# A change to a kernel

A Trainium2 kernel in raw Bass. Each change is traced through the code before it is run; then its result is given, and at the end why.

## The inputs

From the reference program:

~~~python
kernel_name = 'mk_rec_standalone_d1_rec_r8_9dac78'
~~~

The reference program's inputs, by name, type and shape:

~~~text
r_cont_feats: float32 [2048, 13]
r_cat_feats: int32 [2048, 26]
L0_rec_bias: float32 [1]
L0_rec_cat_t1: float32 [26, 12500]
L0_rec_cat_t2: float32 [26, 12500, 64]
L0_rec_cont_t1: float32 [13]
L0_rec_cont_t2: float32 [13, 64]
L0_rec_W1: float32 [2496, 1024]
L0_rec_b1: float32 [1024]
L0_rec_g1: float32 [1024]
L0_rec_be1: float32 [1024]
L0_rec_W2: float32 [1024, 512]
L0_rec_b2: float32 [512]
L0_rec_g2: float32 [512]
L0_rec_be2: float32 [512]
L0_rec_W3: float32 [512, 1]
L0_rec_b3: float32 [1]
~~~

## The kernel

This version passes the check below. Parts that the changes do not touch are left out, as marked.

~~~python
from contextlib import ExitStack
import concourse.bass as bass
from concourse import mybir
BATCH, CAT, CONT, VOCAB, DIM = 2048, 26, 13, 12500, 64
H1, H2 = 1024, 512
P = 128
EPS = 1e-5
TILES = BATCH // P
BT = 2
BLOCKS = TILES // BT
BC = BT * P
KT = CAT // 2
ROW = DIM + 1
PAIR = 2 * ROW
GROUPS = [(0, 4), (4, 8), (8, KT)]
C1 = H1 // P
C2 = H2 // P
ACC_BANKS = C1 * BC // 512
XT = 4
TP = 3
CONT_KT = -(-CONT // 2)
NB2 = 512
N2 = BATCH // NB2
EMPTY = 1
NORM_PARTS = [(0, 2), (2, C1)]
FM_STEPS = 8
PAR = 3 * C1 + 4 * C2 + 2
def build(nc, table, cat, cont_t, cont_tab, cont_diag, w1, w2, params, out):
    f32, f32r = mybir.dt.float32, mybir.dt.float32r
    i32, bf16 = mybir.dt.int32, mybir.dt.bfloat16
    ACT, ALU, AX = mybir.ActivationFunctionType, mybir.AluOpType, mybir.AxisListType
    ds = bass.ds
    base = -(-nc.sbuf_base // 32) * 32
    cursor = [base]
    def place(name, shape, dtype, size=4):
        n = size
        for d in shape[1:]:
            n *= d
        t = nc.alloc_sbuf_tensor_at(name, shape, dtype, offset=cursor[0])
        cursor[0] += -(-n // 32) * 32
        assert cursor[0] <= nc.sbuf_usable_end, (name, cursor[0])
        return t
    w1hi_at = cursor[0]
    w1hi = place("w1hi", [P, KT, H1], f32r)
    w1lo_at = cursor[0]
    w1lo = place("w1lo", [P, KT, H1], f32r)
    h1 = place("h1", [P, C1, BATCH], f32)
    emb = place("emb", [P, BT, KT * PAIR], f32)
    xhi = place("xhi", [P, XT, BC], f32r)
    xlo = place("xlo", [P, XT, BC], f32r)
    m_sb = place("m_sb", [CONT, H1], f32)
    cont_sb = place("cont_sb", [CONT, BC], f32)
    cont_sq = place("cont_sq", [CONT, BC], f32)
    ctab = place("ctab", [CONT, ROW], f32)
    ctab_sq = place("ctab_sq", [CONT, DIM], f32)
# ... lines 56 to 60 left out
    ident = place("ident", [P, P], f32)
    par = place("par", [P, PAR], f32)
# ... lines 63 to 75 left out
    stats1 = place("stats1", [P, C1, BLOCKS, 6], f32)
    mv1 = place("mv1", [P, C1, 2], f32)
    bn1 = place("bn1", [P, 5, C1], f32)
# ... lines 79 to 82 left out
    hhi = nc.alloc_sbuf_tensor_at("hhi", [P, C1, NB2], f32r, offset=w1hi_at + 4 * kt_bytes)
    hlo = nc.alloc_sbuf_tensor_at("hlo", [P, C1, NB2], f32r, offset=w1lo_at + 8 * kt_bytes)
    hfull = nc.alloc_sbuf_tensor_at("hfull", [P, 2, NB2], f32, offset=w1hi_at + 8 * kt_bytes)
# ... lines 86 to 89 left out
    fm = place("fm", [P, TILES], f32)
    stats2 = place("stats2", [P, C2, N2, 6], f32)
    mv2 = place("mv2", [P, C2, 2], f32)
    bn2 = place("bn2", [P, 5, C2], f32)
    zsum = place("zsum", [P, TILES], f32)
    prob = place("prob", [P, TILES, 2], f32)
    zpart = place("zpart", [P, TILES], f32)
    W2RAW_KT, W2LO_KT = 3, 7
    raw = h1[:, :, :].rearrange("p c (s n) -> p (c s) n", n=H1)
    RAW_SLOTS = C1 * BATCH // H1
    def raw_slot(k):
        return CONT_KT + k if k < RAW_SLOTS - CONT_KT else k - (RAW_SLOTS - CONT_KT)
    STD, RSTD, SCALE, MEAN_SCALE, SHIFT = range(5)
    b1, g1, be1 = (par[:, i * C1:(i + 1) * C1] for i in range(3))
    b2, g2, be2, w3 = (par[:, 3 * C1 + i * C2:3 * C1 + (i + 1) * C2] for i in range(4))
    bias_col, b3_col = par[:, PAR - 2:PAR - 1], par[:, PAR - 1:PAR]
    with ExitStack() as ctx:
        bank = [ctx.enter_context(nc.psum_tensor(f"bank{i}", [P, 512], f32)) for i in range(8)]
        acc = [bank[c * BC // 512][:, c * BC % 512:c * BC % 512 + BC] for c in range(C1)]
        tp = [bank[ACC_BANKS + i][:, 0:BC] for i in range(TP)]
        misc = bank[7][:, 0:BT * 128].rearrange("p (j c) -> p j c", j=BT)
        def sem(name):
            return ctx.enter_context(nc.semaphore(name))
        idx_in, par_in, diag_in, ctab_in = sem("idx_in"), sem("par_in"), sem("diag_in"), sem("ctab_in")
        wc_in = sem("wc_in")
        raw_in = [sem(f"raw_in{k}") for k in range(KT)]
        cont_in = sem("cont_in")
        off_made, ident_zero, ident_made = sem("off_made"), sem("ident_zero"), sem("ident_made")
        idx_step = sem("idx_step")
        idx_ready = [sem(f"idx_ready{g}") for g in range(len(GROUPS))]
        gathered = [sem(f"gathered{k}") for k in range(KT)]
        group_open = sem("group_open")
        m_done, m_ready = sem("m_done"), sem("m_ready")
        cnorm_ready, cont_sq_ready, cont_used = sem("cnorm_ready"), sem("cont_sq_ready"), sem("cont_used")
        w1hi_ready, w1_ready = sem("w1hi_ready"), sem("w1_ready")
        transposed, xhi_ready = sem("transposed"), sem("xhi_ready")
        split_done = [sem(f"split_done{s}") for s in range(TP)]
        x_used = [sem(f"x_used{s}") for s in range(XT)]
        acc_full = sem("acc_full")
# ... lines 129 to 133 left out
        stats1_done, mean1_ready = sem("stats1_done"), sem("mean1_ready")
        std1_ready, norm1_ready = sem("std1_ready"), sem("norm1_ready")
# ... lines 136 to 138 left out
        h_high, h_full, h_split = sem("h_high"), sem("h_full"), sem("h_split")
        h_used = [sem(f"h_used{k}") for k in range(C1 - 1)]
        acc2_full, acc2_free = sem("acc2_full"), sem("acc2_free")
        stats2_done, mean2_ready = sem("stats2_done"), sem("mean2_ready")
        std2_ready, norm2_ready = sem("std2_ready"), sem("norm2_ready")
        fin_step = sem("fin_step")
        out2_ready, u_ready = sem("out2_ready"), sem("u_ready")
        z_transposed, z_ready, prob_ready, neg_ready = (
            sem("z_transposed"), sem("z_ready"), sem("prob_ready"), sem("neg_ready"))
        out_done = sem("out_done")
        TP_USES = [len(range(s, KT, TP)) for s in range(TP)]
        X_USES = [len(range(s, KT - 1, XT)) for s in range(XT)]
        def bank2(n, m):
            return bank[(n + 1) % 2 * C2 + m][:, :]
        W2HI_AT = {8: (0, 1), 9: (2, 3), 10: (4, 5), 11: (6, 7)}
# ... lines 154 to 156 left out
        def _(sp):
# ... lines 158 to 163 left out
            for k in range(KT):
                if k == RAW_SLOTS - CONT_KT:
                    sp.wait_ge(m_done, 1)
                sp.dma_start(raw[:, raw_slot(k), :], w1[k * P:(k + 1) * P, :]).then_inc(raw_in[k], 16)
            with sp.Fori(0, BLOCKS) as b:
                sp.wait_ge(cont_used, b + EMPTY)
                sp.dma_start(cont_sb[:, :], cont_t[:, ds(b * BC, BC)]).then_inc(cont_in, 16)
            s = W2RAW_KT % XT
            sp.wait_ge(x_used[s], X_USES[s] * (BLOCKS - 1) + W2RAW_KT // XT + 1 + EMPTY)
            for k in range(C1):
                sp.dma_start(w2raw[:, k, :], w2[k * P:(k + 1) * P, :]).then_inc(w2_in, 16)
            sp.wait_ge(neg_ready, 1)
            sp.wait_ge(prob_ready, 1)
# ... lines 177 to 202 left out
        def _(act):
            act.dma_start(diag[:, :], cont_diag).then_inc(diag_in, 16)
            act.dma_start(ctab[:, :], cont_tab).then_inc(ctab_in, 16)
            act.dma_start(par[:, :], params).then_inc(par_in, 16)
            for free in (*squared, *acc_free):
                act.sem_inc(free, EMPTY)
            act.wait_ge(ctab_in, 16)
            nc.scalar.activation(ctab_sq[:, :], ctab[:, 0:DIM], ACT.Square,
                                 accum_out=cnorm[:, :]).then_inc(cnorm_ready, 1)
            for k in range(KT):
                act.wait_ge(raw_in[k], 16)
                nc.scalar.activation(w1hi[:, k, :], raw[:, raw_slot(k), :], ACT.Copy).then_inc(w1hi_ready, 1)
                if k == 3:
                    act.wait_ge(m_done, 1)
                    for half in range(2):
                        nc.scalar.activation(m_sb[:, half * 512:(half + 1) * 512], bank[half][0:CONT, :],
                                             ACT.Copy).then_inc(m_ready, 1)
            act.wait_ge(par_in, 16)
            def x_high(b, k):
                s = k % XT
                act.wait_ge(transposed, b * KT + (k + 1))
                if k == 0:
                    act.wait_ge(acc_full, ACC_BANKS * b + EMPTY)
                else:
                    act.wait_ge(x_used[s], X_USES[s] * b + (k // XT + EMPTY))
                nc.scalar.activation(xhi[:, s, :], tp[k % TP], ACT.Copy).then_inc(xhi_ready, 1)
            def square(b, g):
                k0, k1 = GROUPS[g]
                for j in range(BT):
                    rows = emb[:, j, :].rearrange("p (k c) -> p k c", c=PAIR)[:, k0:k1, 1:1 + P]
                    if j:
                        act.wait_ge(squared[g], BT * b + (j + EMPTY))
                    elif g:
                        act.wait_ge(squared[g - 1], BT * b + (BT + EMPTY))
                    else:
                        act.wait_ge(squared[-1], BT * b + EMPTY)
                    nc.scalar.activation(
                        junk[:, 0:(k1 - k0) * P].rearrange("p (k c) -> p k c", c=P), rows, ACT.Square,
                        accum_out=esq[:, ds(b * BT + j, 1), g]).then_inc(squared[g], 1)
            def sums_out(b, m):
                act.wait_ge(acc_full, b * ACC_BANKS + (m + 1 + EMPTY))
                for c in (2 * m, 2 * m + 1):
                    done = nc.scalar.activation(h1[:, c, ds(b * BC, BC)], acc[c], ACT.Identity,
                                                bias=b1[:, c:c + 1])
                done.then_inc(acc_free[m], 1)
            def cont_squares(b):
                act.wait_ge(cont_in, 16 * (b + 1))
                nc.scalar.activation(cont_sq[:, :], cont_sb[:, :], ACT.Square).then_inc(cont_sq_ready, 1)
            with act.Fori(0, BLOCKS - 1) as b:
                cont_squares(b)
                for g, (k0, k1) in enumerate(GROUPS):
# ... lines 254 to 271 left out
            def std(bn, mv, lo, hi, mean_ready, std_ready):
                act.wait_ge(mean_ready, hi)
                nc.scalar.activation(bn[:, STD, lo:hi], mv[:, lo:hi, 1], ACT.Sqrt,
                                     bias=eps[:, :]).then_inc(std_ready, 1)
            def hidden(n, k):
                i = n * C1 + k
                src = h1[:, k, n * NB2:(n + 1) * NB2]
                shift, scale = bn1[:, SHIFT, k:k + 1], bn1[:, SCALE, k:k + 1]
                if n >= 1:
                    if k < C1 - 1:
                        act.wait_ge(h_used[k], n)
                    else:
                        act.wait_ge(acc2_full, n * C2)
                nc.scalar.activation(hhi[:, k, :], src, ACT.Relu, bias=shift, scale=scale).then_inc(h_high, 1)
                if i >= 2:
                    act.wait_ge(h_split, i - 1)
                nc.scalar.activation(hfull[:, i % 2, :], src, ACT.Relu, bias=shift,
                                     scale=scale).then_inc(h_full, 1)
            def sums2_out(n, m):
                act.wait_ge(acc2_full, n * C2 + m + 1)
                nc.scalar.activation(h1[:, m, n * NB2:(n + 1) * NB2], bank2(n, m), ACT.Identity,
                                     bias=b2[:, m:m + 1]).then_inc(acc2_free, 1)
            early = NORM_PARTS[0][1]
            sums_out(b, 0)
            sums_out(b, 1)
            std(bn1, mv1, *NORM_PARTS[0], mean1_ready, std1_ready)
            act.wait_ge(norm1_ready, 1)
            for k in range(early):
                hidden(0, k)
            sums_out(b, 2)
            sums_out(b, 3)
            std(bn1, mv1, *NORM_PARTS[1], mean1_ready, std1_ready)
            act.wait_ge(norm1_ready, 2)
            for k in range(early, C1):
                hidden(0, k)
            square(b, len(GROUPS) - 1)
            for n in range(1, N2):
                for k in range(C1):
                    hidden(n, k)
                for m in range(C2):
                    sums2_out(n - 1, m)
            for m in range(C2):
                sums2_out(N2 - 1, m)
                std(bn2, mv2, m, m + 1, mean2_ready, std2_ready)
                act.wait_ge(norm2_ready, m + 1)
                for n in range(N2):
                    x = h1[:, m, n * NB2:(n + 1) * NB2]
                    nc.scalar.activation(x, x, ACT.Relu, bias=bn2[:, SHIFT, m:m + 1],
                                         scale=bn2[:, SCALE, m:m + 1]).then_inc(out2_ready, 1)
            nc.scalar.activation(warm[:, :], eps[:, :], ACT.Sigmoid)
            act.wait_ge(z_ready, 1)
            nc.scalar.activation(prob[:, :, 1], zsum[:, :], ACT.Sigmoid).then_inc(prob_ready, 1)
        @block.vector
        def _(dve):
            for free in (*summed, *split_done, misc_read, fm_step):
                dve.sem_inc(free, EMPTY)
            nc.vector.memset(eps[:, :], EPS).then_inc(eps_ready, 1)
            count = [0]
            def counted(ins):
                count[0] += 1
                ins.then_inc(idx_step, 1)
                dve.wait_ge(idx_step, count[0])
# ... lines 334 to 365 left out
            def group_sum(b, g):
                k0, k1 = GROUPS[g]
                rows = emb[:, :, :].rearrange("p j (k c) -> p j c k", c=PAIR)[:, :, :, k0:k1]
                nc.vector.tensor_reduce(part[:, g, :].rearrange("p (j c) -> p j c", c=PAIR), rows,
                                        AX.X, ALU.add).then_inc(summed[g], 1)
            def keep_misc(b):
                dve.wait_ge(misc_full, b + 1)
                nc.vector.tensor_copy(misc_sb[:, :, :], misc[:, :, 0:ROW + 1]).then_inc(misc_read, 1)
            def fm_terms(b):
                def done_steps(n):
                    dve.wait_ge(fm_step, FM_STEPS * b + (n + EMPTY))
# ... lines 377 to 400 left out
            def stats(b, m):
                dve.wait_ge(acc_free[m], b + (1 + EMPTY))
                for c in (2 * m, 2 * m + 1):
                    nc.vector.bn_stats(stats1[:, c, ds(b, 1), :].rearrange("p b s -> p (b s)"),
                                       h1[:, c, ds(b * BC, BC)]).then_inc(stats1_done, 1)
# ... lines 406 to 432 left out
            def chained(ins):
                steps[0] += 1
                ins.then_inc(norm_step, 1)
                dve.wait_ge(norm_step, steps[0])
            def norm(bn, mv, g, be, lo, hi, std_ready, part_no, norm_ready):
                dve.wait_ge(std_ready, part_no + 1)
                chained(nc.vector.reciprocal(bn[:, RSTD, lo:hi], bn[:, STD, lo:hi]))
                chained(nc.vector.tensor_tensor(bn[:, SCALE, lo:hi], g[:, lo:hi], bn[:, RSTD, lo:hi], ALU.mult))
                chained(nc.vector.tensor_tensor(bn[:, MEAN_SCALE, lo:hi], mv[:, lo:hi, 0],
                                                bn[:, SCALE, lo:hi], ALU.mult))
                nc.vector.tensor_tensor(bn[:, SHIFT, lo:hi], be[:, lo:hi], bn[:, MEAN_SCALE, lo:hi],
                                        ALU.subtract).then_inc(norm_ready, 1)
            def norm1(part_no):
                lo, hi = NORM_PARTS[part_no]
                dve.wait_ge(stats1_done, C1 * b + hi)
                for c in range(lo, hi):
                    nc.vector.bn_aggr(mv1[:, c, :],
                                      stats1[:, c, :, :].rearrange("p b s -> p (b s)")).then_inc(mean1_ready, 1)
                dve.wait_ge(mean1_ready, hi)
                norm(bn1, mv1, g1, be1, lo, hi, std1_ready, part_no, norm1_ready)
            def h_low(n, k):
                i = n * C1 + k
                dve.wait_ge(h_full, i + 1)
                nc.vector.tensor_tensor(hlo[:, k, :], hfull[:, i % 2, :], hhi[:, k, :].bitcast(f32),
                                        ALU.subtract).then_inc(h_split, 1)
            def statistics2(n, m):
                dve.wait_ge(acc2_free, n * C2 + m + 1)
                nc.vector.bn_stats(stats2[:, m, n, :],
                                   h1[:, m, n * NB2:(n + 1) * NB2]).then_inc(stats2_done, 1)
            early = NORM_PARTS[0][1]
            stats(b, 0)
            norm1(0)
            stats(b, 1)
            for k in range(early):
                h_low(0, k)
            stats(b, 2)
            stats(b, 3)
            norm1(1)
            for k in range(early, C1):
                h_low(0, k)
            group_sum(b, len(GROUPS) - 1)
            fm_terms(b)
            dve.wait_ge(fm_step, FM_STEPS * BLOCKS + EMPTY)
            for g in range(len(GROUPS)):
                dve.wait_ge(squared[g], BT * BLOCKS + EMPTY)
# ... lines 478 to 484 left out
                    h_low(n, k)
                for m in range(C2):
                    statistics2(n - 1, m)
            def z_sum(n):
                dve.wait_ge(z_transposed, n + 1)
                t0, t1 = n * NB2 // P, (n + 1) * NB2 // P
                chained(nc.vector.tensor_reduce(zpart[:, t0:t1],
                                                bank[C2 + n][:, :].rearrange("p (t c) -> p t c", c=P),
                                                AX.X, ALU.add))
            for m in range(C2):
                statistics2(N2 - 1, m)
                dve.wait_ge(stats2_done, (N2 - 1) * C2 + m + 1)
                nc.vector.bn_aggr(mv2[:, m, :],
                                  stats2[:, m, :, :].rearrange("p n s -> p (n s)")).then_inc(mean2_ready, 1)
                dve.wait_ge(mean2_ready, m + 1)
                norm(bn2, mv2, g2, be2, m, m + 1, std2_ready, m, norm2_ready)
                for n in range(N2):
                    cols = slice(n * NB2, (n + 1) * NB2)
                    u, x, w = h1[:, 0, cols], h1[:, m, cols], w3[:, m:m + 1]
                    dve.wait_ge(out2_ready, m * N2 + n + 1)
                    if m == 0:
                        nc.vector.tensor_scalar(u, x, w, None, ALU.mult).then_inc(u_ready, 1)
                    else:
                        dve.wait_ge(u_ready, (m - 1) * N2 + n + 1)
                        nc.vector.scalar_tensor_tensor(out=u, in0=x, scalar=w, in1=u, op0=ALU.mult,
                                                       op1=ALU.add).then_inc(u_ready, 1)
                    if m == C2 - 1 and n >= 1:
                        z_sum(n - 1)
            z_sum(N2 - 1)
            nc.vector.tensor_tensor(zsum[:, :], zpart[:, :], fm[:, :], ALU.add).then_inc(z_ready, 1)
            dve.wait_ge(prob_ready, 1)
            nc.vector.tensor_scalar(prob[:, :, 0], prob[:, :, 1], -1.0, 1.0, ALU.mult, ALU.add).then_inc(neg_ready, 1)
        @block.tensor
        def _(pe):
# ... lines 519 to 529 left out
            pe.wait_ge(ident_made, 1)
            pe.wait_ge(ctab_in, 16)
            pe.wait_ge(cnorm_ready, 1)
            pe.wait_ge(m_ready, 2)
            with pe.Fori(0, BLOCKS) as b:
                def transpose(k):
                    s = k % TP
                    pe.wait_ge(gathered[k], 16 * 2 * BT * (b + 1))
                    pe.wait_ge(split_done[s], TP_USES[s] * b + (k // TP + EMPTY))
                    for j in range(BT):
                        done = nc.tensor.transpose(tp[s][:, j * P:(j + 1) * P],
                                                   emb[:, j, k * PAIR + 1:k * PAIR + 1 + P], ident[:, :])
                    done.then_inc(transposed, 1)
                def multiply(k):
                    s = k % XT
                    pe.wait_ge(split_done[k % TP], TP_USES[k % TP] * b + (k // TP + 1 + EMPTY))
                    pe.wait_ge(w1_ready, k + 1)
                    last = k == KT - 1
                    for c in range(C1):
                        cols = slice(c * P, (c + 1) * P)
                        for n, (w, x) in enumerate(((w1hi, xhi), (w1hi, xlo), (w1lo, xhi))):
                            done = nc.tensor.matmul(acc[c], w[:, k, cols], x[:, s, :], start=False,
                                                    stop=(last and n == 2), skip_group_check=True)
                        if last and c % 2:
                            done.then_inc(acc_full, 1)
                    if not last:
                        done.then_inc(x_used[s], 1)
                transpose(0)
                pe.wait_ge(cont_in, 16 * (b + 1))
                pe.wait_ge(misc_read, b + EMPTY)
                pe.wait_ge(cont_sq_ready, b + 1)
                for j in range(BT):
                    cols = slice(j * P, (j + 1) * P)
                    nc.tensor.matmul(misc[:, j, 0:ROW], cont_sb[:, cols], ctab[:, :], start=True, stop=True)
                    done = nc.tensor.matmul(misc[:, j, ROW:ROW + 1], cont_sq[:, cols], cnorm[:, :],
                                            start=True, stop=True)
                done.then_inc(misc_full, 1)
                for c in range(C1):
                    if c % 2 == 0:
                        pe.wait_ge(acc_free[c // 2], b + EMPTY)
                    done = nc.tensor.matmul(acc[c], m_sb[:, c * P:(c + 1) * P], cont_sb[:, :],
                                            start=(c % 2 == 0), stop=False, skip_group_check=True)
                done.then_inc(cont_used, 1)
                for k in range(1, KT):
                    transpose(k)
                    multiply(k - 1)
                multiply(KT - 1)
            terms = ((w2hi, hhi), (w2lo, hhi), (w2hi, hlo))
            def products(n, k, m, which):
                cols = slice(m * P, (m + 1) * P)
                for i in which:
                    w, x = terms[i]
                    done = nc.tensor.matmul(bank2(n, m), w[:, k, cols], x[:, k, :],
                                            start=(k == 0 and i == 0), stop=(k == C1 - 1 and i == 2))
                if k == C1 - 1 and i == 2:
                    done.then_inc(acc2_full, 1)
                return done
# ... lines 587 to 604 left out
            for m in range(C2):
                for k in range(C1):
                    if m == 0:
                        pe.wait_ge(h_split, n * C1 + k + 1)
                    products(n, k, m, (0, 1, 2))
            for n in range(N2):
                pe.wait_ge(u_ready, (C2 - 1) * N2 + n + 1)
                for t in range(NB2 // P):
                    done = nc.tensor.transpose(bank[C2 + n][:, t * P:(t + 1) * P],
                                               h1[:, 0, n * NB2 + t * P:n * NB2 + (t + 1) * P], ident[:, :])
                done.then_inc(z_transposed, 1)
def kernel(**inputs):
    import numpy as np
    import concourse.bacc as bacc
    from concourse.bass_utils import run_bass_kernel_spmd
    x = {k.replace("L0_rec_", ""): np.asarray(v) for k, v in inputs.items()}
    table = np.empty((CAT, VOCAB, ROW), np.float32)
    table[0::2, :, 0], table[0::2, :, 1:] = x["cat_t1"][0::2], x["cat_t2"][0::2]
    table[1::2, :, DIM], table[1::2, :, :DIM] = x["cat_t1"][1::2], x["cat_t2"][1::2]
    cat = np.ascontiguousarray(x["r_cat_feats"].reshape(P, TILES * CAT))
    cont_t = np.ascontiguousarray(x["r_cont_feats"].reshape(P, TILES, CONT).transpose(2, 1, 0).reshape(CONT, BATCH))
    cont_tab = np.concatenate([x["cont_t2"], x["cont_t1"][:, None]], axis=1)
    cont_diag = np.zeros((P, CONT_KT, CONT), np.float32)
    for f in range(CONT):
        cont_diag[(f % 2) * DIM:(f % 2 + 1) * DIM, f // 2, f] = x["cont_t2"][f]
    cols = [x[n].reshape(-1, P).T for n in ("b1", "g1", "be1", "b2", "g2", "be2", "W3")]
    cols += [np.broadcast_to(x[n].reshape(1, 1), (P, 1)) for n in ("bias", "b3")]
    arrays = {
        "table": table.reshape(CAT * VOCAB, ROW), "cat": cat, "cont_t": cont_t, "cont_tab": cont_tab,
        "cont_diag": cont_diag.reshape(P, CONT_KT * CONT), "w1": x["W1"], "w2": x["W2"],
        "params": np.concatenate(cols, axis=1),
    }
    arrays = {f"in_{k}": np.ascontiguousarray(v) for k, v in arrays.items()}
    nc = bacc.Bacc("TRN2", target_bir_lowering=False, num_devices=1)
    args = [nc.dram_tensor(k, v.shape, mybir.dt.from_np(v.dtype), kind="ExternalInput").ap()
            for k, v in arrays.items()]
    out = nc.dram_tensor("out", (BATCH, 2), mybir.dt.float32, kind="ExternalOutput").ap()
    build(nc, *args, out.rearrange("(p t) c -> p (t c)", p=P))
    r = run_bass_kernel_spmd(nc, [arrays], core_ids=[0])
    return r.results[0]["out"]
~~~

## The check

Each version is built for the chip and then run in the instruction-level simulator with its race detector on. The run must end, and the outputs must be finite and agree with the reference within bounds. A version can fail by a data race, a semaphore race, a deadlock, NaN or inf, wrong values, a read of memory that it has not written, or a refusal by the build. The simulator fills memory that was never written with NaN and refuses most reads of bytes that still belong to an earlier tile. The race detector takes semaphore waits and drains, with what follows from them, as order. Queue order serves between TensorE's matmuls and transposes, except in the row-tile case below; on another engine it does not order a compute instruction's write after an earlier compute instruction's read, whatever the distance. It also counts as data races, when nothing orders them, two engines on one PSUM bank and 32-partition quadrant, reads included; two matmuls from different row tiles of one tiling mode into one bank and quadrant; and two Pool instructions in which different Q7 cores both read or both write the same 16 partitions, the cores being counted from each operand's start partition. A wait on an engine's compute instruction covers its earlier compute instructions. Most reads of SBUF or PSUM bytes last written under another tensor's name are refused, padding included.

## Change 1, to the kernel above

~~~diff
--- before.py
+++ after.py
@@ -22,10 +22,11 @@
 NB2 = 512
 N2 = BATCH // NB2
 EMPTY = 1
-NORM_PARTS = [(0, 2), (2, C1)]
+NORM_PARTS = [(0, 1), (1, 2), (2, 4), (4, 6), (6, 8)]
 FM_STEPS = 8
-PAR = 3 * C1 + 4 * C2 + 2
-def build(nc, table, cat, cont_t, cont_tab, cont_diag, w1, w2, params, out):
+PAR = 2 * C1 + 4 * C2 + 2
+CROWS = CONT + 1
+def build(nc, table, cat, cont_t, cont_tab, cont_diag, w1, w2, b1_row, params, out):
     f32, f32r = mybir.dt.float32, mybir.dt.float32r
     i32, bf16 = mybir.dt.int32, mybir.dt.bfloat16
     ACT, ALU, AX = mybir.ActivationFunctionType, mybir.AluOpType, mybir.AxisListType
@@ -48,8 +49,8 @@
     emb = place("emb", [P, BT, KT * PAIR], f32)
     xhi = place("xhi", [P, XT, BC], f32r)
     xlo = place("xlo", [P, XT, BC], f32r)
-    m_sb = place("m_sb", [CONT, H1], f32)
-    cont_sb = place("cont_sb", [CONT, BC], f32)
+    m_sb = place("m_sb", [CROWS, H1], f32)
+    cont_sb = place("cont_sb", [CROWS, BC], f32)
     cont_sq = place("cont_sq", [CONT, BC], f32)
     ctab = place("ctab", [CONT, ROW], f32)
     ctab_sq = place("ctab_sq", [CONT, DIM], f32)
@@ -93,25 +94,27 @@
     bn2 = place("bn2", [P, 5, C2], f32)
     zsum = place("zsum", [P, TILES], f32)
     prob = place("prob", [P, TILES, 2], f32)
-    zpart = place("zpart", [P, TILES], f32)
+    ones = place("ones", [P, 1], f32)
+    out_shift = place("out_shift", [P, 1], f32)
     W2RAW_KT, W2LO_KT = 3, 7
     raw = h1[:, :, :].rearrange("p c (s n) -> p (c s) n", n=H1)
     RAW_SLOTS = C1 * BATCH // H1
     def raw_slot(k):
         return CONT_KT + k if k < RAW_SLOTS - CONT_KT else k - (RAW_SLOTS - CONT_KT)
     STD, RSTD, SCALE, MEAN_SCALE, SHIFT = range(5)
-    b1, g1, be1 = (par[:, i * C1:(i + 1) * C1] for i in range(3))
-    b2, g2, be2, w3 = (par[:, 3 * C1 + i * C2:3 * C1 + (i + 1) * C2] for i in range(4))
+    g1, be1 = (par[:, i * C1:(i + 1) * C1] for i in range(2))
+    b2, g2, be2, w3 = (par[:, 2 * C1 + i * C2:2 * C1 + (i + 1) * C2] for i in range(4))
     bias_col, b3_col = par[:, PAR - 2:PAR - 1], par[:, PAR - 1:PAR]
     with ExitStack() as ctx:
         bank = [ctx.enter_context(nc.psum_tensor(f"bank{i}", [P, 512], f32)) for i in range(8)]
         acc = [bank[c * BC // 512][:, c * BC % 512:c * BC % 512 + BC] for c in range(C1)]
         tp = [bank[ACC_BANKS + i][:, 0:BC] for i in range(TP)]
+        z = bank[4][:, 0:TILES]
         misc = bank[7][:, 0:BT * 128].rearrange("p (j c) -> p j c", j=BT)
         def sem(name):
             return ctx.enter_context(nc.semaphore(name))
         idx_in, par_in, diag_in, ctab_in = sem("idx_in"), sem("par_in"), sem("diag_in"), sem("ctab_in")
-        wc_in = sem("wc_in")
+        wc_in, b1_in, cont_ones = sem("wc_in"), sem("b1_in"), sem("cont_ones")
         raw_in = [sem(f"raw_in{k}") for k in range(KT)]
         cont_in = sem("cont_in")
         off_made, ident_zero, ident_made = sem("off_made"), sem("ident_zero"), sem("ident_made")
@@ -143,8 +146,9 @@
         std2_ready, norm2_ready = sem("std2_ready"), sem("norm2_ready")
         fin_step = sem("fin_step")
         out2_ready, u_ready = sem("out2_ready"), sem("u_ready")
-        z_transposed, z_ready, prob_ready, neg_ready = (
-            sem("z_transposed"), sem("z_ready"), sem("prob_ready"), sem("neg_ready"))
+        ones_ready, shift_ready, own_step = sem("ones_ready"), sem("shift_ready"), sem("own_step")
+        z_done, z_ready, prob_ready, neg_ready = (
+            sem("z_done"), sem("z_ready"), sem("prob_ready"), sem("neg_ready"))
         out_done = sem("out_done")
         TP_USES = [len(range(s, KT, TP)) for s in range(TP)]
         X_USES = [len(range(s, KT - 1, XT)) for s in range(XT)]
@@ -165,9 +169,10 @@
                 if k == RAW_SLOTS - CONT_KT:
                     sp.wait_ge(m_done, 1)
                 sp.dma_start(raw[:, raw_slot(k), :], w1[k * P:(k + 1) * P, :]).then_inc(raw_in[k], 16)
+            sp.wait_ge(cont_ones, 1)
             with sp.Fori(0, BLOCKS) as b:
                 sp.wait_ge(cont_used, b + EMPTY)
-                sp.dma_start(cont_sb[:, :], cont_t[:, ds(b * BC, BC)]).then_inc(cont_in, 16)
+                sp.dma_start(cont_sb[0:CONT, :], cont_t[:, ds(b * BC, BC)]).then_inc(cont_in, 16)
             s = W2RAW_KT % XT
             sp.wait_ge(x_used[s], X_USES[s] * (BLOCKS - 1) + W2RAW_KT // XT + 1 + EMPTY)
             for k in range(C1):
@@ -204,6 +209,7 @@
             act.dma_start(diag[:, :], cont_diag).then_inc(diag_in, 16)
             act.dma_start(ctab[:, :], cont_tab).then_inc(ctab_in, 16)
             act.dma_start(par[:, :], params).then_inc(par_in, 16)
+            act.dma_start(m_sb[CONT:CROWS, :], b1_row).then_inc(b1_in, 16)
             for free in (*squared, *acc_free):
                 act.sem_inc(free, EMPTY)
             act.wait_ge(ctab_in, 16)
@@ -215,7 +221,7 @@
                 if k == 3:
                     act.wait_ge(m_done, 1)
                     for half in range(2):
-                        nc.scalar.activation(m_sb[:, half * 512:(half + 1) * 512], bank[half][0:CONT, :],
+                        nc.scalar.activation(m_sb[0:CONT, half * 512:(half + 1) * 512], bank[half][0:CONT, :],
                                              ACT.Copy).then_inc(m_ready, 1)
             act.wait_ge(par_in, 16)
             def x_high(b, k):
@@ -242,12 +248,14 @@
             def sums_out(b, m):
                 act.wait_ge(acc_full, b * ACC_BANKS + (m + 1 + EMPTY))
                 for c in (2 * m, 2 * m + 1):
-                    done = nc.scalar.activation(h1[:, c, ds(b * BC, BC)], acc[c], ACT.Identity,
-                                                bias=b1[:, c:c + 1])
+                    done = nc.scalar.activation(h1[:, c, ds(b * BC, BC)], acc[c], ACT.Copy)
                 done.then_inc(acc_free[m], 1)
+            def last_sums_out(m):
+                act.wait_ge(stats1_done, C1 * (BLOCKS - 1) + 2 * m + 2)
+                sums_out(BLOCKS - 1, m)
             def cont_squares(b):
                 act.wait_ge(cont_in, 16 * (b + 1))
-                nc.scalar.activation(cont_sq[:, :], cont_sb[:, :], ACT.Square).then_inc(cont_sq_ready, 1)
+                nc.scalar.activation(cont_sq[:, :], cont_sb[0:CONT, :], ACT.Square).then_inc(cont_sq_ready, 1)
             with act.Fori(0, BLOCKS - 1) as b:
                 cont_squares(b)
                 for g, (k0, k1) in enumerate(GROUPS):
@@ -273,51 +281,83 @@
                 act.wait_ge(mean_ready, hi)
                 nc.scalar.activation(bn[:, STD, lo:hi], mv[:, lo:hi, 1], ACT.Sqrt,
                                      bias=eps[:, :]).then_inc(std_ready, 1)
-            def hidden(n, k):
-                i = n * C1 + k
+            def std1(part_no):
+                std(bn1, mv1, *NORM_PARTS[part_no], mean1_ready, std1_ready)
+            def hidden_high(n, k):
                 src = h1[:, k, n * NB2:(n + 1) * NB2]
-                shift, scale = bn1[:, SHIFT, k:k + 1], bn1[:, SCALE, k:k + 1]
                 if n >= 1:
                     if k < C1 - 1:
                         act.wait_ge(h_used[k], n)
                     else:
                         act.wait_ge(acc2_full, n * C2)
-                nc.scalar.activation(hhi[:, k, :], src, ACT.Relu, bias=shift, scale=scale).then_inc(h_high, 1)
+                nc.scalar.activation(hhi[:, k, :], src, ACT.Relu, bias=bn1[:, SHIFT, k:k + 1],
+                                     scale=bn1[:, SCALE, k:k + 1]).then_inc(h_high, 1)
+            def hidden_full(n, k):
+                i = n * C1 + k
                 if i >= 2:
                     act.wait_ge(h_split, i - 1)
-                nc.scalar.activation(hfull[:, i % 2, :], src, ACT.Relu, bias=shift,
-                                     scale=scale).then_inc(h_full, 1)
+                nc.scalar.activation(hfull[:, i % 2, :], h1[:, k, n * NB2:(n + 1) * NB2], ACT.Relu,
+                                     bias=bn1[:, SHIFT, k:k + 1],
+                                     scale=bn1[:, SCALE, k:k + 1]).then_inc(h_full, 1)
             def sums2_out(n, m):
-                act.wait_ge(acc2_full, n * C2 + m + 1)
+                act.wait_ge(stats2_done, n * C2 + m + 1)
                 nc.scalar.activation(h1[:, m, n * NB2:(n + 1) * NB2], bank2(n, m), ACT.Identity,
                                      bias=b2[:, m:m + 1]).then_inc(acc2_free, 1)
-            early = NORM_PARTS[0][1]
-            sums_out(b, 0)
-            sums_out(b, 1)
-            std(bn1, mv1, *NORM_PARTS[0], mean1_ready, std1_ready)
+            std1(0)
             act.wait_ge(norm1_ready, 1)
-            for k in range(early):
-                hidden(0, k)
-            sums_out(b, 2)
-            sums_out(b, 3)
-            std(bn1, mv1, *NORM_PARTS[1], mean1_ready, std1_ready)
+            hidden_high(0, 0)
+            std1(1)
+            hidden_full(0, 0)
             act.wait_ge(norm1_ready, 2)
-            for k in range(early, C1):
-                hidden(0, k)
+            hidden_high(0, 1)
+            hidden_full(0, 1)
+            std1(2)
+            last_sums_out(0)
+            act.wait_ge(norm1_ready, 3)
+            hidden_high(0, 2)
+            hidden_full(0, 2)
+            last_sums_out(1)
+            std1(3)
+            hidden_high(0, 3)
+            hidden_full(0, 3)
+            act.wait_ge(norm1_ready, 4)
+            hidden_high(0, 4)
+            hidden_full(0, 4)
+            std1(4)
+            last_sums_out(2)
+            hidden_high(0, 5)
+            hidden_full(0, 5)
+            last_sums_out(3)
+            act.wait_ge(norm1_ready, 5)
+            for k in range(6, C1):
+                hidden_high(0, k)
+                hidden_full(0, k)
             square(b, len(GROUPS) - 1)
             for n in range(1, N2):
                 for k in range(C1):
-                    hidden(n, k)
+                    hidden_high(n, k)
+                    hidden_full(n, k)
                 for m in range(C2):
                     sums2_out(n - 1, m)
-            for m in range(C2):
+            def out2(m, n):
+                act.wait_ge(acc2_free, (N2 - 1) * C2 + (m + 1 if n == N2 - 1 else 0))
+                x = h1[:, m, n * NB2:(n + 1) * NB2]
+                nc.scalar.activation(x, x, ACT.Relu, bias=bn2[:, SHIFT, m:m + 1],
+                                     scale=bn2[:, SCALE, m:m + 1]).then_inc(out2_ready, 1)
+            for m in range(C2 - 1):
+                std(bn2, mv2, m, m + 1, mean2_ready, std2_ready)
                 sums2_out(N2 - 1, m)
-                std(bn2, mv2, m, m + 1, mean2_ready, std2_ready)
                 act.wait_ge(norm2_ready, m + 1)
                 for n in range(N2):
-                    x = h1[:, m, n * NB2:(n + 1) * NB2]
-                    nc.scalar.activation(x, x, ACT.Relu, bias=bn2[:, SHIFT, m:m + 1],
-                                         scale=bn2[:, SCALE, m:m + 1]).then_inc(out2_ready, 1)
+                    out2(m, n)
+            m = C2 - 1
+            std(bn2, mv2, m, m + 1, mean2_ready, std2_ready)
+            act.wait_ge(norm2_ready, m + 1)
+            for n in range(1, N2 - 1):
+                out2(m, n)
+            act.wait_ge(shift_ready, 1)
+            nc.scalar.activation(h1[:, m, (N2 - 1) * NB2:], bank2(N2 - 1, m), ACT.Relu, bias=out_shift[:, :],
+                                 scale=bn2[:, SCALE, m:m + 1]).then_inc(out2_ready, 1)
             nc.scalar.activation(warm[:, :], eps[:, :], ACT.Sigmoid)
             act.wait_ge(z_ready, 1)
             nc.scalar.activation(prob[:, :, 1], zsum[:, :], ACT.Sigmoid).then_inc(prob_ready, 1)
@@ -326,6 +366,7 @@
             for free in (*summed, *split_done, misc_read, fm_step):
                 dve.sem_inc(free, EMPTY)
             nc.vector.memset(eps[:, :], EPS).then_inc(eps_ready, 1)
+            nc.vector.memset(cont_sb[:, :], 1.0).then_inc(cont_ones, 1)
             count = [0]
             def counted(ins):
                 count[0] += 1
@@ -434,42 +475,66 @@
                 steps[0] += 1
                 ins.then_inc(norm_step, 1)
                 dve.wait_ge(norm_step, steps[0])
-            def norm(bn, mv, g, be, lo, hi, std_ready, part_no, norm_ready):
+            def norm(bn, mv, bias, g, be, lo, hi, std_ready, part_no, norm_ready):
                 dve.wait_ge(std_ready, part_no + 1)
                 chained(nc.vector.reciprocal(bn[:, RSTD, lo:hi], bn[:, STD, lo:hi]))
                 chained(nc.vector.tensor_tensor(bn[:, SCALE, lo:hi], g[:, lo:hi], bn[:, RSTD, lo:hi], ALU.mult))
-                chained(nc.vector.tensor_tensor(bn[:, MEAN_SCALE, lo:hi], mv[:, lo:hi, 0],
-                                                bn[:, SCALE, lo:hi], ALU.mult))
+                if bias is None:
+                    chained(nc.vector.tensor_tensor(bn[:, MEAN_SCALE, lo:hi], mv[:, lo:hi, 0],
+                                                    bn[:, SCALE, lo:hi], ALU.mult))
+                else:
+                    chained(nc.vector.scalar_tensor_tensor(
+                        out=bn[:, MEAN_SCALE, lo:hi], in0=mv[:, lo:hi, 0], scalar=bias[:, lo:hi],
+                        in1=bn[:, SCALE, lo:hi], op0=ALU.add, op1=ALU.mult))
                 nc.vector.tensor_tensor(bn[:, SHIFT, lo:hi], be[:, lo:hi], bn[:, MEAN_SCALE, lo:hi],
                                         ALU.subtract).then_inc(norm_ready, 1)
+            def last_stats(c):
+                dve.wait_ge(acc_full, b * ACC_BANKS + (c // 2 + 1 + EMPTY))
+                nc.vector.bn_stats(stats1[:, c, b, :], acc[c]).then_inc(stats1_done, 1)
+            def mean1(c):
+                dve.wait_ge(stats1_done, C1 * b + c + 1)
+                nc.vector.bn_aggr(mv1[:, c, :],
+                                  stats1[:, c, :, :].rearrange("p b s -> p (b s)")).then_inc(mean1_ready, 1)
             def norm1(part_no):
                 lo, hi = NORM_PARTS[part_no]
-                dve.wait_ge(stats1_done, C1 * b + hi)
-                for c in range(lo, hi):
-                    nc.vector.bn_aggr(mv1[:, c, :],
-                                      stats1[:, c, :, :].rearrange("p b s -> p (b s)")).then_inc(mean1_ready, 1)
                 dve.wait_ge(mean1_ready, hi)
-                norm(bn1, mv1, g1, be1, lo, hi, std1_ready, part_no, norm1_ready)
+                norm(bn1, mv1, None, g1, be1, lo, hi, std1_ready, part_no, norm1_ready)
             def h_low(n, k):
                 i = n * C1 + k
                 dve.wait_ge(h_full, i + 1)
                 nc.vector.tensor_tensor(hlo[:, k, :], hfull[:, i % 2, :], hhi[:, k, :].bitcast(f32),
                                         ALU.subtract).then_inc(h_split, 1)
             def statistics2(n, m):
-                dve.wait_ge(acc2_free, n * C2 + m + 1)
-                nc.vector.bn_stats(stats2[:, m, n, :],
-                                   h1[:, m, n * NB2:(n + 1) * NB2]).then_inc(stats2_done, 1)
-            early = NORM_PARTS[0][1]
-            stats(b, 0)
+                dve.wait_ge(acc2_full, n * C2 + m + 1)
+                nc.vector.bn_stats(stats2[:, m, n, :], bank2(n, m)).then_inc(stats2_done, 1)
+            last_stats(0)
+            mean1(0)
+            last_stats(1)
             norm1(0)
-            stats(b, 1)
-            for k in range(early):
+            mean1(1)
+            last_stats(2)
+            last_stats(3)
+            norm1(1)
+            mean1(2)
+            mean1(3)
+            h_low(0, 0)
+            h_low(0, 1)
+            norm1(2)
+            last_stats(4)
+            last_stats(5)
+            mean1(4)
+            mean1(5)
+            h_low(0, 2)
+            last_stats(6)
+            last_stats(7)
+            mean1(6)
+            mean1(7)
+            norm1(3)
+            h_low(0, 3)
+            norm1(4)
+            for k in range(4, C1):
                 h_low(0, k)
-            stats(b, 2)
-            stats(b, 3)
-            norm1(1)
-            for k in range(early, C1):
-                h_low(0, k)
+            nc.vector.memset(ones[:, :], 1.0).then_inc(ones_ready, 1)
             group_sum(b, len(GROUPS) - 1)
             fm_terms(b)
             dve.wait_ge(fm_step, FM_STEPS * BLOCKS + EMPTY)
@@ -485,33 +550,41 @@
                     h_low(n, k)
                 for m in range(C2):
                     statistics2(n - 1, m)
-            def z_sum(n):
-                dve.wait_ge(z_transposed, n + 1)
-                t0, t1 = n * NB2 // P, (n + 1) * NB2 // P
-                chained(nc.vector.tensor_reduce(zpart[:, t0:t1],
-                                                bank[C2 + n][:, :].rearrange("p (t c) -> p t c", c=P),
-                                                AX.X, ALU.add))
-            for m in range(C2):
-                statistics2(N2 - 1, m)
+            def weighted(m, n):
+                cols = slice(n * NB2, (n + 1) * NB2)
+                u, x, w = h1[:, 0, cols], h1[:, m, cols], w3[:, m:m + 1]
+                if m == 0:
+                    nc.vector.tensor_scalar(u, x, w, None, ALU.mult).then_inc(u_ready, 1)
+                else:
+                    dve.wait_ge(u_ready, (m - 1) * N2 + n + 1)
+                    nc.vector.scalar_tensor_tensor(out=u, in0=x, scalar=w, in1=u, op0=ALU.mult,
+                                                   op1=ALU.add).then_inc(u_ready, 1)
+            def mean2(m):
                 dve.wait_ge(stats2_done, (N2 - 1) * C2 + m + 1)
                 nc.vector.bn_aggr(mv2[:, m, :],
                                   stats2[:, m, :, :].rearrange("p n s -> p (n s)")).then_inc(mean2_ready, 1)
                 dve.wait_ge(mean2_ready, m + 1)
-                norm(bn2, mv2, g2, be2, m, m + 1, std2_ready, m, norm2_ready)
-                for n in range(N2):
-                    cols = slice(n * NB2, (n + 1) * NB2)
-                    u, x, w = h1[:, 0, cols], h1[:, m, cols], w3[:, m:m + 1]
-                    dve.wait_ge(out2_ready, m * N2 + n + 1)
-                    if m == 0:
-                        nc.vector.tensor_scalar(u, x, w, None, ALU.mult).then_inc(u_ready, 1)
-                    else:
-                        dve.wait_ge(u_ready, (m - 1) * N2 + n + 1)
-                        nc.vector.scalar_tensor_tensor(out=u, in0=x, scalar=w, in1=u, op0=ALU.mult,
-                                                       op1=ALU.add).then_inc(u_ready, 1)
-                    if m == C2 - 1 and n >= 1:
-                        z_sum(n - 1)
-            z_sum(N2 - 1)
-            nc.vector.tensor_tensor(zsum[:, :], zpart[:, :], fm[:, :], ALU.add).then_inc(z_ready, 1)
+            for m in range(C2):
+                statistics2(N2 - 1, m)
+                mean2(m)
+                norm(bn2, mv2, b2, g2, be2, m, m + 1, std2_ready, m, norm2_ready)
+                if m < C2 - 1:
+                    for n in range(N2):
+                        dve.wait_ge(out2_ready, m * N2 + n + 1)
+                        weighted(m, n)
+            dve.wait_ge(norm2_ready, C2)
+            scale, shift = bn2[:, SCALE, m:m + 1], bn2[:, SHIFT, m:m + 1]
+            nc.vector.scalar_tensor_tensor(out=out_shift[:, :], in0=scale, scalar=b2[:, m:m + 1], in1=shift,
+                                           op0=ALU.mult, op1=ALU.add).then_inc(shift_ready, 1)
+            own = h1[:, m, 0:NB2]
+            nc.vector.tensor_scalar(own, own, scale, shift, ALU.mult, ALU.add).then_inc(own_step, 1)
+            dve.wait_ge(own_step, 1)
+            nc.vector.tensor_scalar(own, own, 0.0, w3[:, m:m + 1], ALU.max, ALU.mult).then_inc(own_step, 1)
+            for n in range(1, N2):
+                dve.wait_ge(out2_ready, m * N2 + n)
+                weighted(m, n)
+            dve.wait_ge(z_done, 1)
+            nc.vector.tensor_tensor(zsum[:, :], z, fm[:, :], ALU.add).then_inc(z_ready, 1)
             dve.wait_ge(prob_ready, 1)
             nc.vector.tensor_scalar(prob[:, :, 0], prob[:, :, 1], -1.0, 1.0, ALU.mult, ALU.add).then_inc(neg_ready, 1)
         @block.tensor
@@ -531,36 +604,51 @@
             pe.wait_ge(ctab_in, 16)
             pe.wait_ge(cnorm_ready, 1)
             pe.wait_ge(m_ready, 2)
-            with pe.Fori(0, BLOCKS) as b:
-                def transpose(k):
-                    s = k % TP
-                    pe.wait_ge(gathered[k], 16 * 2 * BT * (b + 1))
-                    pe.wait_ge(split_done[s], TP_USES[s] * b + (k // TP + EMPTY))
-                    for j in range(BT):
-                        done = nc.tensor.transpose(tp[s][:, j * P:(j + 1) * P],
-                                                   emb[:, j, k * PAIR + 1:k * PAIR + 1 + P], ident[:, :])
-                    done.then_inc(transposed, 1)
-                def multiply(k):
-                    s = k % XT
-                    pe.wait_ge(split_done[k % TP], TP_USES[k % TP] * b + (k // TP + 1 + EMPTY))
-                    pe.wait_ge(w1_ready, k + 1)
-                    last = k == KT - 1
-                    for c in range(C1):
-                        cols = slice(c * P, (c + 1) * P)
-                        for n, (w, x) in enumerate(((w1hi, xhi), (w1hi, xlo), (w1lo, xhi))):
-                            done = nc.tensor.matmul(acc[c], w[:, k, cols], x[:, s, :], start=False,
-                                                    stop=(last and n == 2), skip_group_check=True)
-                        if last and c % 2:
-                            done.then_inc(acc_full, 1)
-                    if not last:
-                        done.then_inc(x_used[s], 1)
-                transpose(0)
+            pe.wait_ge(b1_in, 16)
+            def transpose(b, k):
+                s = k % TP
+                pe.wait_ge(gathered[k], 16 * 2 * BT * (b + 1))
+                pe.wait_ge(split_done[s], TP_USES[s] * b + (k // TP + EMPTY))
+                for j in range(BT):
+                    done = nc.tensor.transpose(tp[s][:, j * P:(j + 1) * P],
+                                               emb[:, j, k * PAIR + 1:k * PAIR + 1 + P], ident[:, :])
+                done.then_inc(transposed, 1)
+            def product(k, c, w, x, stop=False):
+                return nc.tensor.matmul(acc[c], w[:, k, c * P:(c + 1) * P], x[:, k % XT, :], start=False,
+                                        stop=stop, skip_group_check=True)
+            def multiply(b, k):
+                pe.wait_ge(split_done[k % TP], TP_USES[k % TP] * b + (k // TP + 1 + EMPTY))
+                pe.wait_ge(w1_ready, k + 1)
+                last = k == KT - 1
+                for c in range(C1):
+                    product(k, c, w1hi, xhi)
+                    product(k, c, w1hi, xlo)
+                    done = product(k, c, w1lo, xhi, stop=last)
+                    if last and c % 2:
+                        done.then_inc(acc_full, 1)
+                if not last:
+                    done.then_inc(x_used[k % XT], 1)
+            def multiply_last(b):
+                k = KT - 1
+                pe.wait_ge(xhi_ready, KT * (b + 1))
+                pe.wait_ge(w1_ready, k + 1)
+                for m in range(ACC_BANKS):
+                    pair = (2 * m, 2 * m + 1)
+                    for c in pair:
+                        product(k, c, w1hi, xhi)
+                        product(k, c, w1lo, xhi)
+                    if m == 0:
+                        pe.wait_ge(split_done[k % TP], TP_USES[k % TP] * b + (k // TP + 1 + EMPTY))
+                    for c in pair:
+                        done = product(k, c, w1hi, xlo, stop=True)
+                    done.then_inc(acc_full, 1)
+            def continuous(b):
                 pe.wait_ge(cont_in, 16 * (b + 1))
                 pe.wait_ge(misc_read, b + EMPTY)
                 pe.wait_ge(cont_sq_ready, b + 1)
                 for j in range(BT):
                     cols = slice(j * P, (j + 1) * P)
-                    nc.tensor.matmul(misc[:, j, 0:ROW], cont_sb[:, cols], ctab[:, :], start=True, stop=True)
+                    nc.tensor.matmul(misc[:, j, 0:ROW], cont_sb[0:CONT, cols], ctab[:, :], start=True, stop=True)
                     done = nc.tensor.matmul(misc[:, j, ROW:ROW + 1], cont_sq[:, cols], cnorm[:, :],
                                             start=True, stop=True)
                 done.then_inc(misc_full, 1)
@@ -570,10 +658,20 @@
                     done = nc.tensor.matmul(acc[c], m_sb[:, c * P:(c + 1) * P], cont_sb[:, :],
                                             start=(c % 2 == 0), stop=False, skip_group_check=True)
                 done.then_inc(cont_used, 1)
+            with pe.Fori(0, BLOCKS - 1) as b:
+                transpose(b, 0)
+                continuous(b)
                 for k in range(1, KT):
-                    transpose(k)
-                    multiply(k - 1)
-                multiply(KT - 1)
+                    transpose(b, k)
+                    multiply(b, k - 1)
+                multiply(b, KT - 1)
+            b = BLOCKS - 1
+            transpose(b, 0)
+            continuous(b)
+            for k in range(1, KT):
+                multiply(b, k - 1)
+                transpose(b, k)
+            multiply_last(b)
             terms = ((w2hi, hhi), (w2lo, hhi), (w2hi, hlo))
             def products(n, k, m, which):
                 cols = slice(m * P, (m + 1) * P)
@@ -607,12 +705,23 @@
                     if m == 0:
                         pe.wait_ge(h_split, n * C1 + k + 1)
                     products(n, k, m, (0, 1, 2))
-            for n in range(N2):
-                pe.wait_ge(u_ready, (C2 - 1) * N2 + n + 1)
-                for t in range(NB2 // P):
-                    done = nc.tensor.transpose(bank[C2 + n][:, t * P:(t + 1) * P],
-                                               h1[:, 0, n * NB2 + t * P:n * NB2 + (t + 1) * P], ident[:, :])
-                done.then_inc(z_transposed, 1)
+            def z_part(x, t, w, start, stop):
+                return nc.tensor.matmul(z[:, t:t + 1], x[:, t * P:(t + 1) * P], w, start=start, stop=stop,
+                                        skip_group_check=True)
+            own = range(NB2 // P)
+            pe.wait_ge(acc2_free, (N2 - 1) * C2)
+            pe.wait_ge(ones_ready, 1)
+            pe.wait_ge(u_ready, (C2 - 2) * N2 + 1)
+            for t in own:
+                z_part(h1[:, 0, :], t, ones[:, :], t == 0, False)
+            pe.wait_ge(own_step, 2)
+            for t in own:
+                z_part(h1[:, C2 - 1, :], t, ones[:, :], False, True)
+            for n in range(1, N2):
+                pe.wait_ge(u_ready, (C2 - 1) * N2 + n)
+                for t in range(n * NB2 // P, (n + 1) * NB2 // P):
+                    done = z_part(h1[:, 0, :], t, ones[:, :], False, True)
+            done.then_inc(z_done, 1)
 def kernel(**inputs):
     import numpy as np
     import concourse.bacc as bacc
@@ -627,11 +736,12 @@
     cont_diag = np.zeros((P, CONT_KT, CONT), np.float32)
     for f in range(CONT):
         cont_diag[(f % 2) * DIM:(f % 2 + 1) * DIM, f // 2, f] = x["cont_t2"][f]
-    cols = [x[n].reshape(-1, P).T for n in ("b1", "g1", "be1", "b2", "g2", "be2", "W3")]
+    cols = [x[n].reshape(-1, P).T for n in ("g1", "be1", "b2", "g2", "be2", "W3")]
     cols += [np.broadcast_to(x[n].reshape(1, 1), (P, 1)) for n in ("bias", "b3")]
     arrays = {
         "table": table.reshape(CAT * VOCAB, ROW), "cat": cat, "cont_t": cont_t, "cont_tab": cont_tab,
         "cont_diag": cont_diag.reshape(P, CONT_KT * CONT), "w1": x["W1"], "w2": x["W2"],
+        "b1_row": x["b1"].reshape(1, H1),
         "params": np.concatenate(cols, axis=1),
     }
     arrays = {f"in_{k}": np.ascontiguousarray(v) for k, v in arrays.items()}
~~~

### Trace

1. Hunks in order.
 - NORM_PARTS becomes five parts. PAR drops the b1 columns. CROWS is 14, and `b1_row` is a new argument.
 - `m_sb` and `cont_sb` grow to 14 rows.
 - `zpart` goes; `ones` and `out_shift` come. `par` slices are renumbered.
 - `z` is bank 4 columns 0:16. Semaphores `b1_in`, `cont_ones`, `ones_ready`, `shift_ready`, `own_step`, `z_done` are new.
 - SP waits for `cont_ones` and loads rows 0:13. ACT loads row 13 of `m_sb`.
 - ACT: `sums_out` is Copy, the last block and hidden layer are reordered, `sums2_out` waits on `stats2_done`, and the tail is split with one fused Relu from PSUM.
 - DVE: `memset` of `cont_sb`, statistics straight from PSUM in the last block and layer 2, and the `own` path.
 - PE: last block peeled, `multiply_last`, and `z_part` matmuls.
 - Host: `b1_row` added, b1 dropped from the params.

2. Parameters. The columns are g1, be1 (16), then b2, g2, be2, W3 (16), then bias and b3: 34 = PAR. The slices start at 0, 8, 16, 20, 24, 28, which match. The dictionary puts `b1_row` between w2 and params, as in build's argument list. Space: `par` goes from 192 to 160 bytes, `zpart` gives back 64 and the new columns take 64, so the layout shrinks.

3. Is row 13 defined in both operands? `memset(cont_sb[:, :], 1.0)` starts at partition 0 and increments `cont_ones`. SP waits for it before any DMA into 0:13, and PE waits for `cont_in`, so the chain reaches PE. For `m_sb` the DMA writes 13:14, ACT writes 0:13, and PE waits for `b1_in` 16 and `m_ready` 2. Later cont loads never touch row 13. The product adds 1.0*b1[h] in every block, so Copy replaces Identity with bias. `cont_squares` and the misc matmul read 0:CONT, so no stray row enters. Closed.

4. Last block on PE, b=7. The order is transpose(0), continuous, then multiply(k-1), transpose(k). multiply(k-1) needs `split_done` of k-1, hence only transpose(k-1), already issued. transpose(k) needs the slot freed by k-3. No cycle. For k=12 the slot is s=0, and `x_high` waits for `x_used[0]` >= 3*7+4=25. X_USES[0]=3 over k=0,4,8 gives 24+EMPTY by block 7, which is met.

5. `multiply_last`: `xhi_ready` >= 104 = 13*8, one per `x_high`. The low half is read only after `split_done[0]`, waited at m=0 before the first xlo product. All three products reach each c before `acc_full` rises. Terms only change order. The `x_low` lines are left out; its `split_done` count keeps the old expression.

6. PSUM in the last block. `last_stats(c)` waits for `acc_full` >= 28+c//2+2, so bank c//2 is finished while PE works on the next bank. Does ACT read the same bank as DVE? `last_sums_out(m)` waits for `stats1_done` >= 56+2m+2: 58, 60, 62, 64, after both statistics of bank m. DVE does not return to that bank. No collision.

7. ACT against DVE, by hand.
 - DVE stats 0, mean 0, stats 1; ACT std 1; DVE norm 1, mean 1, stats 2 and 3. ACT high(0,0), std 2, full 1. DVE norm 2, means 2 and 3, `h_low` 0.
 - ACT high 1, full 2 (i=1, no split wait), std 3 (mean 4), sums 0 (58). DVE `h_low` 1, norm 3, stats 4 and 5, means 4 and 5.
 - ACT full 3 (h_split>=1); DVE `h_low` 2, stats 6 and 7, means 6 and 7. ACT sums 1, std 4 (mean 6), full 4 (split>=2); DVE norm 4, `h_low` 3.
 - ACT waits norm 4, full 5 (split>=3), std 5. DVE norm 5, `h_low` 4. ACT sums 2, full 6 (split>=4), sums 3, norm 5, then k=6 and 7.
 Each high(0,k) follows the norm of its part: k=3 under norm 3, k=5 under norm 4. It runs through.

8. hhi lies over w1hi k=4..7, hfull over k=8, hlo over w1lo k=8..11. The first write to hhi now follows only bank 0's `acc_full`. Do banks 1 to 3 still read those bytes? `multiply_last` reads k=12 only. The matmuls of k<=11 precede the signalling matmul, and the Trainium skill's TensorE matmul page has matmuls completing in program order. The overlap is safe.

9. The new ACT writes of h1 columns 1792:2048 lost their old path through `stats`. hidden(3,k) reads them on ACT. hidden_full(n,k) waits for `h_split`; that means DVE waited for an `h_full` issued after `last_sums_out(3)`, which covers the earlier writes. That wait is long past by n=3. PE's first layer-2 write to banks 0..3 is at n=1; it needs `h_high` >= 9, from an ACT instruction issued after the last sums, even if the unprinted lines hold no more.

10. Layer 2. `statistics2` waits for `acc2_full` n*4+m+1 and reads the bank; `sums2_out` waits for `stats2_done` of the same number. `acc2_free` thus frees the bank after both readers. The ACT write over columns that `hidden` read follows PE's completion through DVE, so the write after read is ordered.

11. Bias algebra. Stored x = p+b2; MEAN_SCALE = (mean+b2)*scale, so scale*x+SHIFT is right. For the fused piece out_shift = scale*b2+SHIFT, so scale*p+out_shift gives the same. DVE waits for `norm2_ready` 4 before reading both; ACT waits for `shift_ready`. Bank 3 has no other user by then.

12. Tail counts. `out2_ready`: 12 for m<3, then 13 and 14 (n=1,2), 15 (fused). DVE waits for 12+n: 13, 14, 15. `acc2_free` ends at 15; out2 asks for 13, 14, 15 for n=3 and 12 otherwise, ordering ACT's own reads after its writes. `u_ready`: PE waits for 9 (weighted(2,0)), then 13, 14, 15, matching DVE's three last increments. `own_step` orders the two in-place steps and PE's read at 2. Removing the fourth `sums2_out` strands nobody.

13. z. n=2 used bank 4; PE waits for `acc2_free` 12, after both DVE and ACT read it. t=0 with start=True clears the bank's bits over all four quadrants (M=128). t=1..15 without start find clear bits and overwrite; the own columns 0..3 accumulate once. This is the zero-region rule in the Trainium skill's PSUM page. The output column is z[p,t] = the sum over 128 rows of column t*128+p, the old zpart layout. Block 0's total is u from m=0..2 plus w3*relu from `own`; each other t takes its u once, after m=3. The final add has one PSUM input and follows `z_done`.

14. Operand legality: ones is a [128,1] fp32 moving operand beside fp32 h1, all 128 rows. `bn_stats` and the fused Relu read PSUM, open to both engines, with fp32 output to SBUF. `tensor_scalar` takes fp32 column scalars, or an immediate with one.

15. Weighing. No deadlock, race or wrong term came out. The riskiest new access is DVE's PSUM statistics beside ACT's evacuation of the same bank, closed by `act.wait_ge(stats1_done, C1 * (BLOCKS - 1) + 2 * m + 2)` and, in layer 2, by `act.wait_ge(stats2_done, n * C2 + m + 1)`. The left-out lines carry the remaining doubt. The forecast is a pass.

Verdict before the run: it passes the check (chance of passing: 84 in 100).

### Result

The version passed the check. It also gave the right result on a Trainium2 chip.

## Why change 1 passed

A near version failed with a data race:

~~~text
RaceCondition: Single-core race (core 0)
READ(h1_51) without proper synchronization with prior op WRITE(h1_51) which is Activation instruction #336, but this READ is only synchronized with Activation instructions through #335.
Prior Instruction I-842 : ACT Activation wait:S[stats2_done]>=13 out=[dt.float32@h1_51_set+1536:[[16384, 128], [1, 512]]] in=[dt.float32@bank0_set:[[512, 128], [1, 512]], dt.float32@par_66_set+16:[[34, 128], [1, 1]], 1, 0] func=ActivationFunctionType.Identity  update:S[acc2_free]++1
[cut]
~~~

From that version to this one:

~~~diff
--- before.py
+++ after.py
@@ -341,4 +341,5 @@
                     sums2_out(n - 1, m)
             def out2(m, n):
+                act.wait_ge(acc2_free, (N2 - 1) * C2 + (m + 1 if n == N2 - 1 else 0))
                 x = h1[:, m, n * NB2:(n + 1) * NB2]
                 nc.scalar.activation(x, x, ACT.Relu, bias=bn2[:, SHIFT, m:m + 1],
~~~

The easiest place to break was ACT reading its own write in `out2(m, N2 - 1)`. `sums2_out(N2 - 1, m)` writes `h1[:, m, 1536:2048]` and `out2` reads it back.

Before the change, `statistics2` waited for `acc2_free`, so `norm2_ready` came after that ACT write. Now `statistics2` waits for `acc2_full` and reads PSUM, and `std` is issued before `sums2_out`. The chain through `norm2_ready` therefore proves only `std`. The line that restores the order is `act.wait_ge(acc2_free, (N2 - 1) * C2 + (m + 1 if n == N2 - 1 else 0))`, which asks for 13, 14, 15 at m = 0, 1, 2.

The near version differs by that line alone. Its message names the write: I-842, Activation #336, `stats2_done` >= 13, output at +1536, so `sums2_out(3, 0)`. The read is proved only through #335, likely `std` for m=0. The reader is not named; it is likely `out2(0, 3)`.

The deciding rule is that queue order on ACT does not order a read after an earlier write. The message shows the checker applying it. The Trainium skill's VectorE page says AWS's compiler treats a same-engine read-after-write as needing a semaphore and reports a stale read of a ScalarE accumulator output used as the next `scale`. The near version on the chip was not run.

The trace in hindsight. The forecast was right. Step 12 decided it, with "ordering ACT's own reads after its writes" and the counts 13, 14, 15. It did not say that `norm2_ready` had stopped covering the write, and step 15 named the PSUM statistics as the riskiest access instead. Steps 5, 8 and 9 leaned on left-out lines: the `x_low` body, `kt_bytes`, and PE's first layer-2 waits. The pass settles those doubts for the checker, and the chip's right result agrees.

To carry over. When statistics move from an SBUF copy to the PSUM source, check whether the semaphore chain that used to run through that copy also ordered the copying engine's later read of its own output, and whether a direct wait replaces it.
